# A change to a kernel

A Trainium2 kernel in Tile for eight cores. Each change is traced through the code before it is run; then its result is given, and at the end why.

## The inputs

From the reference program:

~~~python
kernel_name = 'mk_xattn_ffn_d1_seqx_r4_301bf4'
~~~

The reference program's inputs, by name, type and shape, before any split over the cores:

~~~text
x: bfloat16 [4, 512, 512]
ctx_1024: bfloat16 [4, 512, 256]
L0_xattn_Wq: bfloat16 [128, 256]
L0_xattn_bq: bfloat16 [128]
L0_xattn_Wk: bfloat16 [128, 256]
L0_xattn_bk: bfloat16 [128]
L0_ffn_gate_w: bfloat16 [512, 1536]
L0_ffn_up_w: bfloat16 [512, 1536]
L0_ffn_down_w: bfloat16 [1536, 512]
L0_ffn_gate_scale: bfloat16 [1536]
L0_ffn_up_scale: bfloat16 [1536]
L0_ffn_down_scale: bfloat16 [512]
~~~

## The kernel

This version passes the check below.

~~~python
from concourse import mybir
from concourse.libnrt import (
    TRN2_NUM_CORES_PER_NODE,
    PhysicalAddress,
    get_dma_mask_from_physical,
    logical_to_physical_core_id,
)
from concourse.masks import make_identity
BF = mybir.dt.bfloat16
F32 = mybir.dt.float32
U16 = mybir.dt.uint16
ALU = mybir.AluOpType
ACTF = mybir.ActivationFunctionType
AX = mybir.AxisListType
ET = mybir.EngineType
GROUPS = [list(range(8))]
NODE = TRN2_NUM_CORES_PER_NODE
PIECES = [(0, 0, 256), (0, 256, 256), (1, 0, 256), (1, 256, 256)]
def route_to_rank0(arm):
    rank = arm.logical % 8
    phys0 = logical_to_physical_core_id(arm.logical - rank, arm.node_id_4, trn_type="TRN2")
    return rank, PhysicalAddress.from_phys(phys0), get_dma_mask_from_physical(arm.pa.phys, phys0)
def input_shard_spec():
    ab = ("core_a", "core_b")
    return {
        "x": (ab, "hbm", None),
        "ctx_1024": (ab, None, None),
        "L0_ffn_gate_w": (ab, "hbm"),
        "L0_ffn_up_w": (ab, "hbm"),
        "L0_ffn_down_w": (ab, "hbm"),
        "L0_ffn_down_scale": ("hbm",),
    }
def kernel(tc, ins, outs):
    nc = tc.nc
    out = outs[0]
    x_d, ctx_d = ins["x"], ins["ctx_1024"]
    gw_d, uw_d, dw_d = ins["L0_ffn_gate_w"], ins["L0_ffn_up_w"], ins["L0_ffn_down_w"]
    v, a, g, pe = nc.vector, nc.scalar, nc.gpsimd, nc.tensor
    with tc.sbuf_pool(name="sb", bufs=1) as sb, tc.psum_pool(name="ps", bufs=1) as ps, tc.manual_schedule(
        engines={ET.PE, ET.DVE, ET.Activation, ET.Pool, ET.SP}
    ):
        def S(shape, dt, name):
            return sb.tile(shape, dt, name=name)
        def P(shape, dt, tag, bufs):
            return ps.tile(shape, dt, tag=tag, bufs=bufs, name="ps_" + tag)
        ctx_sb = S([128, 4, 256], BF, "ctx_sb")
        wqk_sb = S([128, 2, 256], BF, "wqk_sb")
        bqk = S([1, 2, 128], BF, "bqk")
        ones = S([1, 1], BF, "ones")
        rows = S([24, 128], BF, "rows")
        x_sb = S([128, 2, 512], BF, "x_sb")
        gw = S([128, 768], BF, "gw")
        uw = S([128, 768], BF, "uw")
        dw = S([128, 3, 256], BF, "dw")
        dsc = S([128, 256], BF, "dsc")
        ident = S([128, 128], BF, "ident")
        mhalf = S([128, 1], F32, "mhalf")
        warm = S([128, 512], BF, "warm")
        onesb = S([128, 128], BF, "onesb")
        avg = S([128, 128], BF, "avg")
        one32 = S([1, 1], F32, "one32")
        order = [(0, 0), (1, 0), (0, 1), (1, 1), (0, 2), (1, 2), (2, 0), (2, 1), (2, 2)]
        mine = [[S([128, 256], BF, f"m{w}{c}") for c in range(3)] for w in range(3)]
        allw = [[S([128, 8, 256], BF, f"aw{w}{c}") for c in range(3)] for w in range(3)]
        oall = [S([128, 7, n], BF, f"oa{q}") for q, (_, _, n) in enumerate(PIECES)]
        ob = [S([128, n], BF, f"ob{q}") for q, (_, _, n) in enumerate(PIECES)]
        cc_cm = tc.collective(
            replica_groups=GROUPS,
            sems=9 + len(PIECES),
            shared_outs=[allw[w][c][:] for w, c in order] + [o[:] for o in oall],
        )
        cc = cc_cm.__enter__()
        inc = [0]
        def send(i, dst, src):
            inc[0] = cc.remote_dma_broadcast_einops(dst[:], src[:], remote_sem=cc.sems[i], repeat="R p f -> S p R f")
        def send_w(i):
            w, c = order[i]
            send(i, allw[w][c], mine[w][c])
        ctx_v = ctx_d[0].rearrange("(k p) c -> p k c", p=128)
        rowv = lambda name: ins[name].rearrange("(o d) -> o d", o=1)
        nc.sync.dma_start(out=ctx_sb[:, 0:2, :], in_=ctx_v[:, 0:2, :])
        nc.sync.dma_start(out=wqk_sb[:, 1, :], in_=ins["L0_xattn_Wk"][:, :])
        nc.sync.dma_start(out=ctx_sb[:, 2:4, :], in_=ctx_v[:, 2:4, :])
        nc.sync.dma_start(out=wqk_sb[:, 0, :], in_=ins["L0_xattn_Wq"][:, :])
        nc.sync.dma_start(out=bqk[:, 0, :], in_=rowv("L0_xattn_bq"))
        nc.sync.dma_start(out=gw[:, 0:256], in_=gw_d[:, 0:256])
        for j in range(2):
            nc.sync.dma_start(out=x_sb[:, j, :], in_=x_d[0, j * 128:(j + 1) * 128, :])
        nc.sync.dma_start(out=uw[:, 0:256], in_=uw_d[:, 0:256])
        nc.sync.dma_start(out=gw[:, 256:768], in_=gw_d[:, 256:768])
        nc.sync.dma_start(out=uw[:, 256:768], in_=uw_d[:, 256:768])
        nc.sync.dma_start(out=dw[:], in_=dw_d.rearrange("(k p) c -> p k c", p=128))
        v.memset(warm[:], 0.0)
        v.memset(ones[:], 1.0)
        make_identity(nc, ident[:])
        g.dma_start(out=bqk[:, 1, :], in_=rowv("L0_xattn_bk"))
        g.memset(onesb[:], 1.0)
        g.memset(avg[:], 2.0 ** -9)
        g.memset(one32[:], 1.0)
        g.memset(mhalf[:], -0.5)
        nc.sync.dma_start(out=rows[0:12, :], in_=ins["L0_ffn_gate_scale"].rearrange("(o d) -> o d", d=128))
        nc.sync.dma_start(out=rows[12:24, :], in_=ins["L0_ffn_up_scale"].rearrange("(o d) -> o d", d=128))
        nc.sync.dma_start(
            out=dsc[:], in_=ins["L0_ffn_down_scale"].rearrange("(o d) -> o d", o=1).broadcast_to([128, 256])
        )
        edum = S([1, 1], F32, "edum")
        a.activation(out=edum[:], in_=warm[0:1, 0:1], func=ACTF.Exp)
        def warmup(n, cols=128, tag="x", bufs=4):
            wps = P([128, 512], F32, tag, bufs)
            for _ in range(n):
                pe.matmul(wps[:, 0:cols], lhsT=warm[:, 0:128], rhs=warm[:, 0:cols], start=True, stop=True)
        warmup(4, 512, "i", 5)
        ex = [[S([128, 256], BF, f"ex{w}{c}") for c in range(3)] for w in range(3)]
        def piece(w, c):
            return dw[:, c, :] if w == 2 else (gw, uw)[w][:, c * 256:(c + 1) * 256]
        def quant_mask(w, c):
            v.tensor_scalar(
                out=ex[w][c][:].bitcast(U16), in0=piece(w, c).bitcast(U16), scalar1=0x7F80, scalar2=None,
                op0=ALU.bitwise_and,
            )
        def quant_scale(w, c):
            v.tensor_scalar(out=ex[w][c][:], in0=ex[w][c][:], scalar1=2.0 ** -6, scalar2=24.0, op0=ALU.max, op1=ALU.mult)
        def quant_round(w, c):
            t = sb.tile([128, 256], BF, tag="qt", bufs=3, name="qt")
            g.tensor_tensor(out=t[:], in0=piece(w, c), in1=ex[w][c][:], op=ALU.add)
            g.tensor_tensor(out=mine[w][c][:], in0=t[:], in1=ex[w][c][:], op=ALU.subtract)
            if w < 2:
                send_w(order.index((w, c)))
        st1 = S([128, 2, 6], F32, "st1")
        mv1 = S([128, 2, 2], F32, "mv1")
        ve1 = S([128, 2], F32, "ve1")
        rs1 = S([128, 2], F32, "rs1")
        mhalf2 = S([128, 2], F32, "mhalf2")
        g.memset(mhalf2[:], -0.5)
        ctxT = S([128, 2, 512], BF, "ctxT")
        wT = S([128, 2, 2, 128], BF, "wT")
        qkT = S([128, 2, 512], BF, "qkT")
        bqf = S([128, 2], F32, "bqf")
        copy = lambda eng: v.tensor_copy if eng == 0 else a.copy
        def ctx_T(h, eng):
            p = P([128, 2, 256], BF, "y", 2)
            for nk in range(2):
                for ck in range(2):
                    pe.transpose(p[:, ck, nk * 128:(nk + 1) * 128], ctx_sb[:, 2 * h + nk, ck * 128:(ck + 1) * 128], ident[:])
            copy(eng)(out=ctxT[:, :, h * 256:(h + 1) * 256], in_=p[:])
        def w_T(w, eng):
            p = P([128, 2, 128], BF, "i", 5)
            for ck in range(2):
                pe.transpose(p[:, ck, :], wqk_sb[:, w, ck * 128:(ck + 1) * 128], ident[:])
            copy(eng)(out=wT[:, w, :, :], in_=p[:])
        def proj(w, h):
            p = P([128, 256], F32, "i", 5)
            for ck in range(2):
                pe.matmul(p[:], lhsT=wT[:, w, ck, :], rhs=ctxT[:, ck, h * 256:(h + 1) * 256], start=ck == 0, stop=ck == 1)
            return p
        def proj_ev(p, w, h, eng):
            o = qkT[:, w, h * 256:(h + 1) * 256]
            if eng == 0:
                v.tensor_scalar(out=o, in0=p[:], scalar1=bqf[:, w:w + 1], scalar2=None, op0=ALU.add)
            else:
                a.activation(out=o, in_=p[:], func=ACTF.Identity, bias=bqf[:, w:w + 1])
        ctx_T(0, 0)
        w_T(1, 1)
        ctx_T(1, 0)
        w_T(0, 1)
        quant_mask(0, 0)
        quant_scale(0, 0)
        quant_round(0, 0)
        bps = P([128, 2], F32, "s", 1)
        k0 = proj(1, 0)
        for w in (1, 0):
            pe.matmul(bps[:, w:w + 1], lhsT=bqk[:, w, :], rhs=ones[:], start=True, stop=True)
        v.tensor_copy(out=bqf[:], in_=bps[:])
        for j in range(2):
            v.bn_stats(out=st1[:, j, :], in_=x_sb[:, j, :])
        k1 = proj(1, 1)
        q0 = proj(0, 0)
        q1 = proj(0, 1)
        proj_ev(k0, 1, 0, 1)
        proj_ev(k1, 1, 1, 1)
        proj_ev(q0, 0, 0, 1)
        proj_ev(q1, 0, 1, 1)
        eT = [S([128, 4, 128], BF, f"eT{mt}") for mt in range(4)]
        nmax = [S([128, 1], F32, f"nmax{mt}") for mt in range(4)]
        dmax = [S([128, 128], BF, f"dmax{mt}") for mt in range(4)]
        rs = [S([128, 1], F32, f"rs{mt}") for mt in range(4)]
        xT = S([128, 4, 256], BF, "xT")
        x2T = S([128, 4, 256], BF, "x2T")
        dg1 = S([128, 2, 128], BF, "dg1")
        nmr = S([128, 2], F32, "nmr")
        rb1 = S([128, 256], F32, "rb1")
        sq = S([128, 4, 256], BF, "sq")
        onec = onesb[:, 0:1]
        E, ET_, Y = {}, {}, {}
        def energy(mt):
            E[mt] = P([128, 512], F32, "i", 5)
            pe.matmul(E[mt][:], lhsT=qkT[:, 0, mt * 128:(mt + 1) * 128], rhs=qkT[:, 1, :], start=True, stop=True)
        def rowmax(mt):
            v.tensor_reduce(out=nmax[mt][:], in_=E[mt][:], axis=AX.X, op=ALU.max, negate=True)
        def diag_max(mt):
            v.tensor_scalar(out=dmax[mt][:], in0=ident[:], scalar1=nmax[mt][:], scalar2=None, op0=ALU.mult)
        def energyT(mt):
            p = ET_[mt] = P([128, 4, 128], F32, *(("y", 2) if mt == 0 else ("i", 5)))
            for nk in range(4):
                pe.matmul(
                    p[:, nk, :], lhsT=qkT[:, 1, nk * 128:(nk + 1) * 128], rhs=qkT[:, 0, mt * 128:(mt + 1) * 128],
                    start=nk == 0, stop=False,
                )
        def sub_max(mt):
            d = dmax[mt][:].rearrange("p (o m) -> p o m", o=1).broadcast_to([128, 4, 128])
            pe.matmul(ET_[mt][:], lhsT=onesb[:], rhs=d, start=False, stop=True)
        def expo(mt):
            a.activation(out=eT[mt][:], in_=ET_[mt][:], func=ACTF.Exp)
        def x_T(j, p):
            for hk in range(4):
                pe.transpose(p[:, hk, j * 128:(j + 1) * 128], x_sb[:, j, hk * 128:(hk + 1) * 128], ident[:])
        def x_T_ev(j, p):
            a.copy(out=xT[:, :, j * 128:(j + 1) * 128], in_=p[:, :, j * 128:(j + 1) * 128])
        def xm(mt):
            p = Y[mt] = P([128, 258], F32, *(("y", 2) if mt < 2 else ("i", 5)))
            for nk in range(4):
                pe.matmul(p[:, 256:257], lhsT=eT[mt][:, nk, :], rhs=onec, start=nk == 0, stop=nk == 3)
            for nk in range(4):
                pe.matmul(p[:, 0:256], lhsT=eT[mt][:, nk, :], rhs=xT[:, nk, :], start=nk == 0, stop=nk == 3)
        def recip(mt):
            v.reciprocal(out=rs[mt][:], in_=Y[mt][:, 256:257])
        xms = [sb.tile([128, 256], BF, name=f"xm{mt}") for mt in range(4)]
        def xm_ev(mt):
            v.scalar_tensor_tensor(out=xms[mt][:], in0=Y[mt][:, 0:256], scalar=rs[mt][:], in1=rb1[:], op0=ALU.mult, op1=ALU.mult)
        def add_x(mt):
            v.tensor_tensor(out=x2T[:, mt, :], in0=xms[mt][:], in1=xT[:, mt, :], op=ALU.add)
        fT = S([128, 12, 256], BF, "fT")
        sc = S([128, 24], F32, "sc")
        rb2 = S([128, 256], F32, "rb2")
        xn2T = S([128, 4, 256], BF, "xn2T")
        x2c = S([128, 4, 256], BF, "x2c")
        waited = set()
        psi = {}
        its = [it for c in range(3) for it in (2 * c, 2 * c + 1, 6 + 2 * c, 7 + 2 * c)]
        NMUL = 6
        def need(w, c):
            i = order.index((w, c))
            if i not in waited:
                waited.add(i)
                cc.wait_inc(cc.sems[i], inc[0], acquire=[allw[w][c][:]])
        def part(it, w, hks):
            half, c, o = it // 6, (it % 6) // 2, (it % 2) * 128
            need(w, c)
            if it not in psi:
                psi[it] = [P([128, 2, 256], F32, "i", 5), 0]
            rhs = xn2T if w == 0 and its.index(it) >= NMUL else x2c
            for hk in hks:
                n = psi[it][1]
                psi[it][1] += 1
                pe.matmul(psi[it][0][:, w, :], lhsT=allw[w][c][:, hk * 2 + half, o:o + 128], rhs=rhs[:, hk, :], start=n == 0, stop=n == 7)
        def gate(it):
            s = sb.tile([128, 256], BF, tag="s", bufs=3, name="s")
            src = psi[it][0][:, 0, :]
            if its.index(it) < NMUL:
                gm = sb.tile([128, 256], F32, tag="gm", bufs=3, name="gm")
                v.tensor_tensor(out=gm[:], in0=src, in1=rb2[:], op=ALU.mult)
                src = gm[:]
            a.activation(out=s[:], in_=src, func=ACTF.Silu, scale=sc[:, it:it + 1])
            return s
        def fuse(it, s):
            v.scalar_tensor_tensor(out=fT[:, it, :], in0=psi[it][0][:, 1, :], scalar=sc[:, 12 + it:13 + it], in1=s[:], op0=ALU.mult, op1=ALU.mult)
        mm = P([128, 512], F32, "s", 1)
        energy(0)
        energy(1)
        energyT(0)
        energy(2)
        energy(3)
        for j in range(2):
            v.bn_aggr(out=mv1[:, j, :], in_=st1[:, j, :])
        quant_mask(1, 0)
        v.tensor_scalar(out=ve1[:], in0=mv1[:, :, 1], scalar1=1e-5, scalar2=None, op0=ALU.add)
        quant_scale(1, 0)
        xp = P([128, 4, 256], BF, "y", 2)
        x_T(0, xp)
        x_T(1, xp)
        x_T_ev(0, xp)
        x_T_ev(1, xp)
        g.tensor_tensor(out=rs1[:], in0=ve1[:], in1=mhalf2[:], op=ALU.pow)
        for j in range(2):
            g.tensor_tensor(out=dg1[:, j, :], in0=ident[:], in1=rs1[:, j:j + 1].broadcast_to([128, 128]), op=ALU.mult)
        quant_round(1, 0)
        rowmax(0)
        quant_mask(0, 1)
        diag_max(0)
        energyT(1)
        sub_max(0)
        expo(0)
        rowmax(1)
        v.scalar_tensor_tensor(out=nmr[:], in0=mv1[:, :, 0], scalar=-1.0, in1=rs1[:], op0=ALU.mult, op1=ALU.mult)
        diag_max(1)
        energyT(2)
        sub_max(1)
        expo(1)
        rowmax(2)
        quant_scale(0, 1)
        diag_max(2)
        rowmax(3)
        quant_mask(1, 1)
        diag_max(3)
        quant_round(0, 1)
        energyT(3)
        for j in range(2):
            pe.matmul(mm[:, j * 128:(j + 1) * 128], lhsT=onesb[:], rhs=dg1[:, j, :], start=True, stop=True)
        a.copy(out=rb1[:], in_=mm[:, 0:256])
        xm(0)
        sub_max(2)
        expo(2)
        sub_max(3)
        expo(3)
        quant_scale(1, 1)
        quant_round(1, 1)
        recip(0)
        xm_ev(0)
        xm(1)
        recip(1)
        add_x(0)
        xm_ev(1)
        xm(2)
        recip(2)
        add_x(1)
        xm_ev(2)
        xm(3)
        recip(3)
        add_x(2)
        xm_ev(3)
        quant_mask(0, 2)
        add_x(3)
        sdum = S([128, 1], F32, "sdum")
        a.activation(out=sdum[:], in_=mhalf[:], func=ACTF.Silu)
        mean = P([128, 256], F32, "y", 2)
        for mt in range(4):
            pe.matmul(mean[:], lhsT=avg[:], rhs=x2T[:, mt, :], start=mt == 0, stop=mt == 3)
        for mt in range(4):
            v.tensor_tensor(out=x2c[:, mt, :], in0=x2T[:, mt, :], in1=mean[:], op=ALU.subtract)
            a.activation(out=sq[:, mt, :], in_=x2c[:, mt, :], func=ACTF.Square)
        quant_scale(0, 2)
        quant_round(0, 2)
        quant_mask(1, 2)
        quant_scale(1, 2)
        ms = P([128, 2], F32, "s", 1)
        rs2 = S([128, 2], F32, "rs2")
        dg2 = S([128, 2, 128], BF, "dg2")
        def ln2_var():
            for j in range(2):
                for mt in range(4):
                    pe.matmul(ms[:, j:j + 1], lhsT=sq[:, mt, j * 128:(j + 1) * 128], rhs=avg[:, 0:1], start=mt == 0, stop=mt == 3)
            v.tensor_scalar(out=ve1[:], in0=ms[:], scalar1=1e-5, scalar2=None, op0=ALU.add)
            g.tensor_tensor(out=rs2[:], in0=ve1[:], in1=mhalf2[:], op=ALU.pow)
        def ln2_bcast():
            for j in range(2):
                v.tensor_scalar(out=dg2[:, j, :], in0=ident[:], scalar1=rs2[:, j:j + 1], scalar2=None, op0=ALU.mult)
            rbp = P([128, 256], F32, "s", 1)
            for j in range(2):
                pe.matmul(rbp[:, j * 128:(j + 1) * 128], lhsT=onesb[:], rhs=dg2[:, j, :], start=True, stop=True)
            a.copy(out=rb2[:], in_=rbp[:])
        scp = P([128, 24], BF, "y", 2)
        pe.transpose(scp[:], rows[:], ident[:24, :24])
        v.tensor_copy(out=sc[:], in_=scp[:])
        x2 = S([128, 2, 512], F32, "x2")
        scaled = [S([128, 256], BF, f"md{c}") for c in range(3)]
        def send_down(c):
            v.tensor_tensor(out=scaled[c][:], in0=mine[2][c][:], in1=dsc[:], op=ALU.mult)
            send(6 + c, allw[2][c], scaled[c])
        def down(q):
            j, c0, n = PIECES[q]
            h = c0 // 256
            p = P([128, n], F32, "y", 2)
            for c in range(3):
                need(2, c)
                for t in range(4):
                    pe.matmul(
                        p[:], lhsT=fT[:, 3 * t + c, j * 128:(j + 1) * 128], rhs=allw[2][c][:, 2 * t + h, :],
                        start=c == 0 and t == 0, stop=c == 2 and t == 3,
                    )
            v.scalar_tensor_tensor(out=ob[q][:], in0=p[:], scalar=rs2[:, j:j + 1], in1=x2[:, j, c0:c0 + n], op0=ALU.mult, op1=ALU.add)
        for hk in range(4):
            for n in range(2):
                for w in range(2):
                    part(its[n], w, [hk])
        ln2_var()
        for w in range(2):
            part(its[2], w, range(4))
        x2p = P([128, 2, 512], BF, "y", 2)
        for j in range(2):
            for hk in range(4):
                pe.transpose(x2p[:, j, hk * 128:(hk + 1) * 128], x2T[:, hk, j * 128:(j + 1) * 128], ident[:])
        for w in range(2):
            part(its[3], w, range(4))
        ln2_bcast()
        quant_round(1, 2)
        for hk in range(4):
            g.tensor_tensor(out=xn2T[:, hk, :], in0=x2c[:, hk, :], in1=rb2[:], op=ALU.mult)
        for w in range(2):
            part(its[4], w, range(4))
        pend = gate(its[0])
        for n, it in enumerate(its):
            cur, pend = pend, None
            if n + 1 < 12 and n < 5:
                pend = gate(its[n + 1])
            fuse(it, cur if cur is not None else gate(it))
            if n + 5 < 12:
                part(its[n + 5], 0, range(4))
                part(its[n + 5], 1, range(4))
            if n < 3:
                quant_mask(2, n)
                quant_scale(2, n)
                quant_round(2, n)
            if 1 <= n < 4:
                send_down(n - 1)
            if n in (4, 5):
                a.activation(out=x2[:, n - 4, :], in_=x2p[:, n - 4, :], func=ACTF.Identity, bias=nmr[:, n - 4:n - 3])
        for q in range(len(PIECES)):
            down(q)
        od = out.rearrange("b (s j p) c -> j p (b s) c", s=2, j=2)
        for arm in tc.SwitchCoreId([ET.Pool, ET.SP], n=512):
            rank, to, mask = route_to_rank0(arm)
            if rank:
                for q in range(len(PIECES)):
                    cc.remote_dma(
                        oall[q][:, rank - 1, :], ob[q][:], remote_sem=cc.sems[9 + q],
                        pid=to.pnc, routing_id=to.rid, dma_engine_mask=mask,
                    )
                continue
            arrivals = 0
            for r in range(1, 8):
                src = logical_to_physical_core_id(arm.logical + r, arm.node_id_4, trn_type="TRN2")
                arrivals += bin(get_dma_mask_from_physical(src, arm.pa.phys)).count("1")
            for q, (j, c0, n) in enumerate(PIECES):
                cc.wait_inc(cc.sems[9 + q], arrivals, acquire=[oall[q][:]])
                nc.sync.dma_start(out=od[j, :, 0, c0:c0 + n], in_=ob[q][:])
                nc.sync.dma_start(out=od[j, :, 1:8, c0:c0 + n], in_=oall[q][:])
        cc_cm.__exit__(None, None, None)
~~~

## The check

Each version is built for the chip and then run in the instruction-level simulator with its race detector on. The run must end, and the outputs must be finite and agree with the reference within bounds. A version can fail by a data race, a semaphore race, a deadlock, NaN or inf, wrong values, a read of memory that it has not written, or a refusal by the build. The simulator fills memory that was never written with NaN and refuses most reads of bytes that still belong to an earlier tile. Tile gives a tile its slot at its first write; tiles of one tag take their slots in the order in which the code first writes them, while other ready work may be reordered; a deadlock over slots is found when the kernel is built. The race detector takes semaphore waits and drains, with what follows from them, as order. Queue order serves between TensorE's matmuls and transposes, except in the row-tile case below; on another engine it does not order a compute instruction's write after an earlier compute instruction's read, whatever the distance. It also counts as data races, when nothing orders them, two engines on one PSUM bank and 32-partition quadrant, reads included; two matmuls from different row tiles of one tiling mode into one bank and quadrant; and two Pool instructions in which different Q7 cores both read or both write the same 16 partitions, the cores being counted from each operand's start partition. A wait on an engine's compute instruction covers its earlier compute instructions. Most reads of SBUF or PSUM bytes last written under another tensor's name are refused, padding included.

## Change 1, to the kernel above

~~~diff
--- before.py
+++ after.py
@@ -25,8 +25,8 @@
     return {
         "x": (ab, "hbm", None),
         "ctx_1024": (ab, None, None),
-        "L0_ffn_gate_w": (ab, "hbm"),
-        "L0_ffn_up_w": (ab, "hbm"),
+        "L0_ffn_gate_w": (None, ab),
+        "L0_ffn_up_w": (None, ab),
         "L0_ffn_down_w": (ab, "hbm"),
         "L0_ffn_down_scale": ("hbm",),
     }
@@ -49,8 +49,7 @@
         ones = S([1, 1], BF, "ones")
         rows = S([24, 128], BF, "rows")
         x_sb = S([128, 2, 512], BF, "x_sb")
-        gw = S([128, 768], BF, "gw")
-        uw = S([128, 768], BF, "uw")
+        wsh = S([128, 4, 384], BF, "wsh")
         dw = S([128, 3, 256], BF, "dw")
         dsc = S([128, 256], BF, "dsc")
         ident = S([128, 128], BF, "ident")
@@ -59,23 +58,22 @@
         onesb = S([128, 128], BF, "onesb")
         avg = S([128, 128], BF, "avg")
         one32 = S([1, 1], F32, "one32")
-        order = [(0, 0), (1, 0), (0, 1), (1, 1), (0, 2), (1, 2), (2, 0), (2, 1), (2, 2)]
-        mine = [[S([128, 256], BF, f"m{w}{c}") for c in range(3)] for w in range(3)]
-        allw = [[S([128, 8, 256], BF, f"aw{w}{c}") for c in range(3)] for w in range(3)]
+        order = [(c, h) for c in range(3) for h in range(2)] + [("d", c) for c in range(3)]
+        mine = {k: S([128, 256], BF, f"m{k[0]}{k[1]}") for k in order}
+        allw = {k: S([128, 8, 256], BF, f"aw{k[0]}{k[1]}") for k in order}
         oall = [S([128, 7, n], BF, f"oa{q}") for q, (_, _, n) in enumerate(PIECES)]
         ob = [S([128, n], BF, f"ob{q}") for q, (_, _, n) in enumerate(PIECES)]
         cc_cm = tc.collective(
             replica_groups=GROUPS,
             sems=9 + len(PIECES),
-            shared_outs=[allw[w][c][:] for w, c in order] + [o[:] for o in oall],
+            shared_outs=[allw[k][:] for k in order] + [o[:] for o in oall],
         )
         cc = cc_cm.__enter__()
         inc = [0]
-        def send(i, dst, src):
-            inc[0] = cc.remote_dma_broadcast_einops(dst[:], src[:], remote_sem=cc.sems[i], repeat="R p f -> S p R f")
-        def send_w(i):
-            w, c = order[i]
-            send(i, allw[w][c], mine[w][c])
+        def send(k):
+            inc[0] = cc.remote_dma_broadcast_einops(
+                allw[k][:], mine[k][:], remote_sem=cc.sems[order.index(k)], repeat="R p f -> S p R f"
+            )
         ctx_v = ctx_d[0].rearrange("(k p) c -> p k c", p=128)
         rowv = lambda name: ins[name].rearrange("(o d) -> o d", o=1)
         nc.sync.dma_start(out=ctx_sb[:, 0:2, :], in_=ctx_v[:, 0:2, :])
@@ -83,12 +81,14 @@
         nc.sync.dma_start(out=ctx_sb[:, 2:4, :], in_=ctx_v[:, 2:4, :])
         nc.sync.dma_start(out=wqk_sb[:, 0, :], in_=ins["L0_xattn_Wq"][:, :])
         nc.sync.dma_start(out=bqk[:, 0, :], in_=rowv("L0_xattn_bq"))
-        nc.sync.dma_start(out=gw[:, 0:256], in_=gw_d[:, 0:256])
+        def load_w(c0, c1):
+            for arm in tc.SwitchCoreId([ET.SP], n=128):
+                src = uw_d if arm.logical % 2 else gw_d
+                nc.sync.dma_start(out=wsh[:, :, c0:c1], in_=src[:, c0:c1].rearrange("(h p) c -> p h c", p=128))
+        load_w(0, 128)
         for j in range(2):
             nc.sync.dma_start(out=x_sb[:, j, :], in_=x_d[0, j * 128:(j + 1) * 128, :])
-        nc.sync.dma_start(out=uw[:, 0:256], in_=uw_d[:, 0:256])
-        nc.sync.dma_start(out=gw[:, 256:768], in_=gw_d[:, 256:768])
-        nc.sync.dma_start(out=uw[:, 256:768], in_=uw_d[:, 256:768])
+        load_w(128, 384)
         nc.sync.dma_start(out=dw[:], in_=dw_d.rearrange("(k p) c -> p k c", p=128))
         v.memset(warm[:], 0.0)
         v.memset(ones[:], 1.0)
@@ -110,22 +110,48 @@
             for _ in range(n):
                 pe.matmul(wps[:, 0:cols], lhsT=warm[:, 0:128], rhs=warm[:, 0:cols], start=True, stop=True)
         warmup(4, 512, "i", 5)
-        ex = [[S([128, 256], BF, f"ex{w}{c}") for c in range(3)] for w in range(3)]
-        def piece(w, c):
-            return dw[:, c, :] if w == 2 else (gw, uw)[w][:, c * 256:(c + 1) * 256]
-        def quant_mask(w, c):
-            v.tensor_scalar(
-                out=ex[w][c][:].bitcast(U16), in0=piece(w, c).bitcast(U16), scalar1=0x7F80, scalar2=None,
-                op0=ALU.bitwise_and,
+        ex = [S([128, 512], BF, f"ex{c}") for c in range(3)]
+        dex = S([128, 768], BF, "dex")
+        qw = [S([128, 512], BF, f"qw{c}") for c in range(3)]
+        qd = [S([128, 256], BF, f"qd{c}") for c in range(3)]
+        dwf = dw[:].rearrange("p k c -> p (k c)")
+        h4 = lambda ap: ap.rearrange("p (h k) -> p h k", k=128)
+        def mask(out, w):
+            v.tensor_scalar(out=out.bitcast(U16), in0=w.bitcast(U16), scalar1=0x7F80, scalar2=None, op0=ALU.bitwise_and)
+        def scale(e):
+            v.tensor_scalar(out=e, in0=e, scalar1=2.0 ** -6, scalar2=24.0, op0=ALU.max, op1=ALU.mult)
+        def quant_mask(c):
+            mask(h4(ex[c][:]), wsh[:, :, c * 128:(c + 1) * 128])
+        def quant_scale(c):
+            scale(ex[c][:])
+        def round_add(eng, c, h):
+            t = sb.tile([128, 256], BF, tag="qt", bufs=4, name="qt")
+            hs = slice(h * 256, (h + 1) * 256)
+            eng.tensor_tensor(out=h4(t[:]), in0=wsh[:, 2 * h:2 * h + 2, c * 128:(c + 1) * 128], in1=h4(ex[c][:, hs]), op=ALU.add)
+            return t
+        def round_sub(eng, c, h, t):
+            hs = slice(h * 256, (h + 1) * 256)
+            eng.tensor_tensor(out=qw[c][:, hs], in0=t[:], in1=ex[c][:, hs], op=ALU.subtract)
+        def quant_round(c):
+            for h in range(2):
+                round_sub(g, c, h, round_add(g, c, h))
+        def col_mean(c, p):
+            for hk in range(4):
+                pe.matmul(p, lhsT=avg[:], rhs=qw[c][:, hk * 128:(hk + 1) * 128], start=hk == 0, stop=hk == 3)
+        def send_centred(c, h, p):
+            v.tensor_tensor(
+                out=h4(mine[c, h][:]), in0=h4(qw[c][:, h * 256:(h + 1) * 256]),
+                in1=p.rearrange("p (o k) -> p o k", o=1).broadcast_to([128, 2, 128]), op=ALU.subtract,
             )
-        def quant_scale(w, c):
-            v.tensor_scalar(out=ex[w][c][:], in0=ex[w][c][:], scalar1=2.0 ** -6, scalar2=24.0, op0=ALU.max, op1=ALU.mult)
-        def quant_round(w, c):
-            t = sb.tile([128, 256], BF, tag="qt", bufs=3, name="qt")
-            g.tensor_tensor(out=t[:], in0=piece(w, c), in1=ex[w][c][:], op=ALU.add)
-            g.tensor_tensor(out=mine[w][c][:], in0=t[:], in1=ex[w][c][:], op=ALU.subtract)
-            if w < 2:
-                send_w(order.index((w, c)))
+            send((c, h))
+        def down_round(c):
+            t = sb.tile([128, 256], BF, tag="qt", bufs=4, name="qt")
+            e = dex[:, c * 256:(c + 1) * 256]
+            g.tensor_tensor(out=t[:], in0=dw[:, c, :], in1=e, op=ALU.add)
+            g.tensor_tensor(out=qd[c][:], in0=t[:], in1=e, op=ALU.subtract)
+        def send_down(c):
+            v.tensor_tensor(out=mine["d", c][:], in0=qd[c][:], in1=dsc[:], op=ALU.mult)
+            send(("d", c))
         st1 = S([128, 2, 6], F32, "st1")
         mv1 = S([128, 2, 2], F32, "mv1")
         ve1 = S([128, 2], F32, "ve1")
@@ -163,16 +189,19 @@
         w_T(1, 1)
         ctx_T(1, 0)
         w_T(0, 1)
-        quant_mask(0, 0)
-        quant_scale(0, 0)
-        quant_round(0, 0)
+        quant_mask(0)
         bps = P([128, 2], F32, "s", 1)
         k0 = proj(1, 0)
         for w in (1, 0):
             pe.matmul(bps[:, w:w + 1], lhsT=bqk[:, w, :], rhs=ones[:], start=True, stop=True)
         v.tensor_copy(out=bqf[:], in_=bps[:])
-        for j in range(2):
-            v.bn_stats(out=st1[:, j, :], in_=x_sb[:, j, :])
+        quant_scale(0)
+        tA = round_add(g, 0, 0)
+        round_sub(g, 0, 0, tA)
+        tB = round_add(v, 0, 1)
+        v.bn_stats(out=st1[:, 0, :], in_=x_sb[:, 0, :])
+        round_sub(v, 0, 1, tB)
+        v.bn_stats(out=st1[:, 1, :], in_=x_sb[:, 1, :])
         k1 = proj(1, 1)
         q0 = proj(0, 0)
         q1 = proj(0, 1)
@@ -199,6 +228,8 @@
             v.tensor_reduce(out=nmax[mt][:], in_=E[mt][:], axis=AX.X, op=ALU.max, negate=True)
         def diag_max(mt):
             v.tensor_scalar(out=dmax[mt][:], in0=ident[:], scalar1=nmax[mt][:], scalar2=None, op0=ALU.mult)
+        def shift():
+            v.scalar_tensor_tensor(out=nmr[:], in0=mv1[:, :, 0], scalar=-1.0, in1=rs1[:], op0=ALU.mult, op1=ALU.mult)
         def energyT(mt):
             p = ET_[mt] = P([128, 4, 128], F32, *(("y", 2) if mt == 0 else ("i", 5)))
             for nk in range(4):
@@ -233,26 +264,26 @@
         sc = S([128, 24], F32, "sc")
         rb2 = S([128, 256], F32, "rb2")
         xn2T = S([128, 4, 256], BF, "xn2T")
-        x2c = S([128, 4, 256], BF, "x2c")
         waited = set()
         psi = {}
-        its = [it for c in range(3) for it in (2 * c, 2 * c + 1, 6 + 2 * c, 7 + 2 * c)]
-        NMUL = 6
-        def need(w, c):
-            i = order.index((w, c))
-            if i not in waited:
-                waited.add(i)
-                cc.wait_inc(cc.sems[i], inc[0], acquire=[allw[w][c][:]])
-        def part(it, w, hks):
-            half, c, o = it // 6, (it % 6) // 2, (it % 2) * 128
-            need(w, c)
+        its = [3 * t + c for c in range(3) for t in range(4)]
+        NMUL = 8
+        def need(k):
+            if k not in waited:
+                waited.add(k)
+                cc.wait_inc(cc.sems[order.index(k)], inc[0], acquire=[allw[k][:]])
+        def part(n, w, hks):
+            c, t = n // 4, n % 4
+            it = its[n]
             if it not in psi:
-                psi[it] = [P([128, 2, 256], F32, "i", 5), 0]
-            rhs = xn2T if w == 0 and its.index(it) >= NMUL else x2c
+                psi[it] = [P([128, 2, 256], F32, *(("y", 2) if n == 5 else ("i", 5))), 0]
+            rhs = xn2T if w == 0 and n >= NMUL else x2T
             for hk in hks:
-                n = psi[it][1]
+                need((c, hk // 2))
+                k = psi[it][1]
                 psi[it][1] += 1
-                pe.matmul(psi[it][0][:, w, :], lhsT=allw[w][c][:, hk * 2 + half, o:o + 128], rhs=rhs[:, hk, :], start=n == 0, stop=n == 7)
+                o = (hk % 2) * 128
+                pe.matmul(psi[it][0][:, w, :], lhsT=allw[c, hk // 2][:, 2 * t + w, o:o + 128], rhs=rhs[:, hk, :], start=k == 0, stop=k == 7)
         def gate(it):
             s = sb.tile([128, 256], BF, tag="s", bufs=3, name="s")
             src = psi[it][0][:, 0, :]
@@ -265,155 +296,153 @@
         def fuse(it, s):
             v.scalar_tensor_tensor(out=fT[:, it, :], in0=psi[it][0][:, 1, :], scalar=sc[:, 12 + it:13 + it], in1=s[:], op0=ALU.mult, op1=ALU.mult)
         mm = P([128, 512], F32, "s", 1)
+        cm = [mm[:, 256:384], mm[:, 384:512], mm[:, 0:128]]
+        xp = P([128, 4, 256], BF, "y", 2)
+        x_T(0, xp)
+        x_T(1, xp)
         energy(0)
         energy(1)
         energyT(0)
         energy(2)
         energy(3)
-        for j in range(2):
-            v.bn_aggr(out=mv1[:, j, :], in_=st1[:, j, :])
-        quant_mask(1, 0)
-        v.tensor_scalar(out=ve1[:], in0=mv1[:, :, 1], scalar1=1e-5, scalar2=None, op0=ALU.add)
-        quant_scale(1, 0)
-        xp = P([128, 4, 256], BF, "y", 2)
-        x_T(0, xp)
-        x_T(1, xp)
+        col_mean(0, cm[0])
+        energyT(1)
         x_T_ev(0, xp)
         x_T_ev(1, xp)
-        g.tensor_tensor(out=rs1[:], in0=ve1[:], in1=mhalf2[:], op=ALU.pow)
-        for j in range(2):
-            g.tensor_tensor(out=dg1[:, j, :], in0=ident[:], in1=rs1[:, j:j + 1].broadcast_to([128, 128]), op=ALU.mult)
-        quant_round(1, 0)
         rowmax(0)
-        quant_mask(0, 1)
+        for j in range(2):
+            v.bn_aggr(out=mv1[:, j, :], in_=st1[:, j, :])
         diag_max(0)
-        energyT(1)
         sub_max(0)
         expo(0)
+        v.tensor_scalar(out=ve1[:], in0=mv1[:, :, 1], scalar1=1e-5, scalar2=None, op0=ALU.add)
+        g.tensor_tensor(out=rs1[:], in0=ve1[:], in1=mhalf2[:], op=ALU.pow)
+        for j in range(2):
+            g.tensor_tensor(out=dg1[:, j, :], in0=ident[:], in1=rs1[:, j:j + 1].broadcast_to([128, 128]), op=ALU.mult)
         rowmax(1)
-        v.scalar_tensor_tensor(out=nmr[:], in0=mv1[:, :, 0], scalar=-1.0, in1=rs1[:], op0=ALU.mult, op1=ALU.mult)
+        send_centred(0, 0, cm[0])
         diag_max(1)
         energyT(2)
         sub_max(1)
         expo(1)
         rowmax(2)
-        quant_scale(0, 1)
+        send_centred(0, 1, cm[0])
         diag_max(2)
-        rowmax(3)
-        quant_mask(1, 1)
-        diag_max(3)
-        quant_round(0, 1)
         energyT(3)
+        sub_max(2)
         for j in range(2):
             pe.matmul(mm[:, j * 128:(j + 1) * 128], lhsT=onesb[:], rhs=dg1[:, j, :], start=True, stop=True)
         a.copy(out=rb1[:], in_=mm[:, 0:256])
+        expo(2)
         xm(0)
-        sub_max(2)
-        expo(2)
+        xm(1)
+        rowmax(3)
+        quant_mask(1)
+        diag_max(3)
         sub_max(3)
         expo(3)
-        quant_scale(1, 1)
-        quant_round(1, 1)
+        quant_scale(1)
+        quant_round(1)
         recip(0)
         xm_ev(0)
-        xm(1)
+        xm(2)
         recip(1)
         add_x(0)
         xm_ev(1)
-        xm(2)
         recip(2)
         add_x(1)
+        for n in range(2):
+            for w in range(2):
+                part(n, w, [0])
+        xm(3)
+        col_mean(1, cm[1])
         xm_ev(2)
-        xm(3)
         recip(3)
         add_x(2)
         xm_ev(3)
-        quant_mask(0, 2)
+        send_centred(1, 0, cm[1])
         add_x(3)
+        quant_mask(2)
+        quant_scale(2)
+        quant_round(2)
         sdum = S([128, 1], F32, "sdum")
         a.activation(out=sdum[:], in_=mhalf[:], func=ACTF.Silu)
-        mean = P([128, 256], F32, "y", 2)
-        for mt in range(4):
-            pe.matmul(mean[:], lhsT=avg[:], rhs=x2T[:, mt, :], start=mt == 0, stop=mt == 3)
-        for mt in range(4):
-            v.tensor_tensor(out=x2c[:, mt, :], in0=x2T[:, mt, :], in1=mean[:], op=ALU.subtract)
-            a.activation(out=sq[:, mt, :], in_=x2c[:, mt, :], func=ACTF.Square)
-        quant_scale(0, 2)
-        quant_round(0, 2)
-        quant_mask(1, 2)
-        quant_scale(1, 2)
-        ms = P([128, 2], F32, "s", 1)
+        for w in range(2):
+            part(2, w, [0])
+        for hk in (1, 2):
+            for n in range(3):
+                for w in range(2):
+                    part(n, w, [hk])
+        scp = P([128, 24], BF, "y", 2)
+        pe.transpose(scp[:], rows[:], ident[:24, :24])
+        x2p = P([128, 2, 512], BF, "y", 2)
+        for j in range(2):
+            for hk in range(4):
+                pe.transpose(x2p[:, j, hk * 128:(hk + 1) * 128], x2T[:, hk, j * 128:(j + 1) * 128], ident[:])
+        for n in range(3):
+            for w in range(2):
+                part(n, w, [3])
+        st2 = S([128, 2, 6], F32, "st2")
+        mv2 = S([128, 2, 2], F32, "mv2")
         rs2 = S([128, 2], F32, "rs2")
         dg2 = S([128, 2, 128], BF, "dg2")
-        def ln2_var():
-            for j in range(2):
-                for mt in range(4):
-                    pe.matmul(ms[:, j:j + 1], lhsT=sq[:, mt, j * 128:(j + 1) * 128], rhs=avg[:, 0:1], start=mt == 0, stop=mt == 3)
-            v.tensor_scalar(out=ve1[:], in0=ms[:], scalar1=1e-5, scalar2=None, op0=ALU.add)
-            g.tensor_tensor(out=rs2[:], in0=ve1[:], in1=mhalf2[:], op=ALU.pow)
-        def ln2_bcast():
-            for j in range(2):
-                v.tensor_scalar(out=dg2[:, j, :], in0=ident[:], scalar1=rs2[:, j:j + 1], scalar2=None, op0=ALU.mult)
-            rbp = P([128, 256], F32, "s", 1)
-            for j in range(2):
-                pe.matmul(rbp[:, j * 128:(j + 1) * 128], lhsT=onesb[:], rhs=dg2[:, j, :], start=True, stop=True)
-            a.copy(out=rb2[:], in_=rbp[:])
-        scp = P([128, 24], BF, "y", 2)
-        pe.transpose(scp[:], rows[:], ident[:24, :24])
+        for j in range(2):
+            v.bn_stats(out=st2[:, j, :], in_=x2p[:, j, :])
+        for j in range(2):
+            v.bn_aggr(out=mv2[:, j, :], in_=st2[:, j, :])
+        send_centred(1, 1, cm[1])
+        v.tensor_scalar(out=ve1[:], in0=mv2[:, :, 1], scalar1=1e-5, scalar2=None, op0=ALU.add)
+        g.tensor_tensor(out=rs2[:], in0=ve1[:], in1=mhalf2[:], op=ALU.pow)
+        shift()
         v.tensor_copy(out=sc[:], in_=scp[:])
+        mask(dex[:], dwf)
+        scale(dex[:])
+        for w in range(2):
+            part(3, w, range(4))
+        col_mean(2, cm[2])
+        for h in range(2):
+            send_centred(2, h, cm[2])
+        for w in range(2):
+            part(4, w, range(4))
+        for j in range(2):
+            v.tensor_scalar(out=dg2[:, j, :], in0=ident[:], scalar1=rs2[:, j:j + 1], scalar2=None, op0=ALU.mult)
+        rbp = P([128, 256], F32, "s", 1)
+        for j in range(2):
+            pe.matmul(rbp[:, j * 128:(j + 1) * 128], lhsT=onesb[:], rhs=dg2[:, j, :], start=True, stop=True)
+        a.copy(out=rb2[:], in_=rbp[:])
+        down_round(0)
+        for hk in range(4):
+            g.tensor_tensor(out=xn2T[:, hk, :], in0=x2T[:, hk, :], in1=rb2[:], op=ALU.mult)
         x2 = S([128, 2, 512], F32, "x2")
-        scaled = [S([128, 256], BF, f"md{c}") for c in range(3)]
-        def send_down(c):
-            v.tensor_tensor(out=scaled[c][:], in0=mine[2][c][:], in1=dsc[:], op=ALU.mult)
-            send(6 + c, allw[2][c], scaled[c])
+        for w in range(2):
+            part(5, w, range(4))
         def down(q):
             j, c0, n = PIECES[q]
             h = c0 // 256
             p = P([128, n], F32, "y", 2)
             for c in range(3):
-                need(2, c)
+                need(("d", c))
                 for t in range(4):
                     pe.matmul(
-                        p[:], lhsT=fT[:, 3 * t + c, j * 128:(j + 1) * 128], rhs=allw[2][c][:, 2 * t + h, :],
+                        p[:], lhsT=fT[:, 3 * t + c, j * 128:(j + 1) * 128], rhs=allw["d", c][:, 2 * t + h, :],
                         start=c == 0 and t == 0, stop=c == 2 and t == 3,
                     )
             v.scalar_tensor_tensor(out=ob[q][:], in0=p[:], scalar=rs2[:, j:j + 1], in1=x2[:, j, c0:c0 + n], op0=ALU.mult, op1=ALU.add)
-        for hk in range(4):
-            for n in range(2):
-                for w in range(2):
-                    part(its[n], w, [hk])
-        ln2_var()
-        for w in range(2):
-            part(its[2], w, range(4))
-        x2p = P([128, 2, 512], BF, "y", 2)
-        for j in range(2):
-            for hk in range(4):
-                pe.transpose(x2p[:, j, hk * 128:(hk + 1) * 128], x2T[:, hk, j * 128:(j + 1) * 128], ident[:])
-        for w in range(2):
-            part(its[3], w, range(4))
-        ln2_bcast()
-        quant_round(1, 2)
-        for hk in range(4):
-            g.tensor_tensor(out=xn2T[:, hk, :], in0=x2c[:, hk, :], in1=rb2[:], op=ALU.mult)
-        for w in range(2):
-            part(its[4], w, range(4))
         pend = gate(its[0])
         for n, it in enumerate(its):
             cur, pend = pend, None
-            if n + 1 < 12 and n < 5:
+            if n + 1 < NMUL:
                 pend = gate(its[n + 1])
             fuse(it, cur if cur is not None else gate(it))
-            if n + 5 < 12:
-                part(its[n + 5], 0, range(4))
-                part(its[n + 5], 1, range(4))
-            if n < 3:
-                quant_mask(2, n)
-                quant_scale(2, n)
-                quant_round(2, n)
-            if 1 <= n < 4:
-                send_down(n - 1)
-            if n in (4, 5):
-                a.activation(out=x2[:, n - 4, :], in_=x2p[:, n - 4, :], func=ACTF.Identity, bias=nmr[:, n - 4:n - 3])
+            if n + 6 < 12:
+                for w in range(2):
+                    part(n + 6, w, range(4))
+            if n in (1, 2):
+                down_round(n)
+            if 2 <= n < 5:
+                send_down(n - 2)
+            if n in (6, 7):
+                a.activation(out=x2[:, n - 6, :], in_=x2p[:, n - 6, :], func=ACTF.Identity, bias=nmr[:, n - 6:n - 5])
         for q in range(len(PIECES)):
             down(q)
         od = out.rearrange("b (s j p) c -> j p (b s) c", s=2, j=2)
~~~

### Trace

1. Hunks in order.
 - Spec: gate and up weights become `(None, ab)`.
 - `gw`/`uw` become `wsh [128,4,384]`. `order`, `mine`, `allw` are keyed `(c,h)` and `("d",c)`; nine semaphores stay.
 - `load_w` puts the weight loads in a `SwitchCoreId([ET.SP], n=128)`.
 - Quantiser rewritten: `ex`, `dex`, `qw`, `qd`, tag `qt` with 4 bufs, `col_mean`, `send_centred`.
 - The start of the stream splits piece 0 between Pool and DVE.
 - `shift()` becomes a function. `x2c` goes; `its`, `NMUL` and `part` change, and one psi moves to tag "y".
 - The middle is reordered, with `cm` slices of `mm` (tag "s") and x_T moved before the energies.
 - LN2 variance comes from `bn_stats` on `x2p`; `ms` and `mean` go.
 - The loop has lookahead 6, and down rounding and sends are shifted.

2. Do shard shapes and rank indices agree? The old `[128,768]` under `(ab,"hbm")` implies a [512,1536] weight, so `(None, ab)` gives [512,384]. Old reads `hk * 2 + half` and unchanged `2 * t + h` show rank = 2·ab + hbm. `arm.logical % 2` picks up on odd ranks, and `part` reads slot `2 * t + w`, where w=1 is up. `"(h p) c -> p h c"` puts row h·128+p in block h, which matches `x2T[:, hk, :]`. For n=5, c=1 and t=1, so it=4; global columns 384+128=512=4·128, which matches `sc[:, 4]`. For n=11, c=2, t=3, it=11. The indices agree.

3. Are the two `load_w` calls complete writes of `wsh`? Columns 0:128 and 128:384 over all four blocks are written on every arm. `quant_mask(0)` reads 0:128; pieces 1 and 2 read the rest. What n=128 means is not on the page; the arm body only uses `arm.logical`, and both parities load the same shape. How a reader outside waits on a DMA inside an arm is the builder's work; each arm issues exactly one DMA per call, so counts do not differ between arms.

4. Is the arithmetic the same? `avg` is 2^-9, and `col_mean` sums 4 matmuls of 128 rows, giving a mean over 512. `send_centred` subtracts it from all blocks, so x2T·(W−mean) equals (x2T−mean)·W. For n<8 gate is multiplied by `rb2`; for n≥8 its rhs is `xn2T = x2T*rb2`. Up stays unnormalised, and `down` applies `rs2`. The variance from `bn_stats` of the transposed `x2T` replaces the mean of squares; `x2p[:, j, :]` holds token j·128+p, as `rs2[:, j]` needs. Additional rounding of centred weights to bf16 is about 2^-9 relative, comparable with the rest.

5. Are the new operands legal? `send_centred` has one PSUM input and one SBUF input on DVE, with a bf16 SBUF output. Pool operands `wsh`, `ex`, `t`, `qw`, `x2T`, `rb2` are all SBUF. `bn_stats` takes a bf16 PSUM read, which the Trainium skill's PSUM page allows for VectorE. No narrow engine write into PSUM appears.

6. Accumulation bits in `mm`: can a start flag break an open group? `col_mean(0)` runs four adjacent matmuls at columns 256:384 and finishes. The two `dg1` matmuls at 0:256 each start and stop. `col_mean(1)` at 384:512 and `col_mean(2)` at 0:128 also run unbroken. The flag clears bits and not data, as the PSUM page states, so `cm[0]` would survive. In a psi bank, w=0 starts at k=0, and w=1 first writes with clear bits and overwrites; the last is k=7. For n=0 the sequence hk 0,1,2,3 times w gives k 0..7. Closed.

7. Can two engines meet on the `mm` bank? DVE reads `cm[0]`; then the `dg1` matmuls write, ACT reads 0:256, PE writes `cm[1]`, DVE reads it. Each change of engine is a same-tile bank dependency that Tile serialises. ACT's `rb1` copy and DVE's `cm[1]` read have the PE write between them. `rbp` takes the "s" slot after `send_centred(2, 1)`, which precedes it in DVE order and does not depend on it.

8. Tag "y", two slots. First writes: ctx0, ctx1, `xp`, ET0, Y0, Y1, `scp`, `x2p`, psi of n=5, then four downs. Y0 takes a slot freed by `x_T_ev` and Y1 the one freed by `expo(0)`, both issued earlier. `scp` follows `xm_ev(0)` and `x2p` follows `xm_ev(1)`. The n=5 psi needs `v.tensor_copy(out=sc[:], in_=scp[:])`, which for its data waits only on earlier PE work. Downs need `x2p` freed at n=6,7 and the psi freed at n=5. No cycle.

9. Tag "i", five slots. First writes: warm, wT1, wT0, k0, k1, q0, q1, E0..E3, ET1, ET2, ET3, Y2, psi0, psi1, Y3, psi2, psi3, psi4, psi6... Does Y3 between psi1 and psi2 hurt? At psi2 the live ones are Y2, psi0, psi1, Y3, psi2. psi3 and psi4 then take the slots of Y2 and Y3, freed by `xm_ev(2)` and `xm_ev(3)`. A strict rotation would give psi4 the slot of psi0, whose gate needs `rb2`, made from matmuls later on PE; but slots come from a free pool, so the freed Y3 slot serves.

10. The loop: n=0 fuses psi0 and `part(6)` takes its slot; likewise to n=4, `part(10)`. At n=5, `fuse` frees a "y" slot, not an "i" one, while `part(11)` wants "i" with psi6..psi10 live. Is that a deadlock? PE must wait for `fuse(its[6])`, written later in the code, on DVE. DVE's work up to there is gate(7)'s multiply, needing psi7 (written at n=1) and `rb2`, then `fuse(6)` with an `s` from ACT made from psi6. Neither DVE, ACT nor Pool work before that point reads psi11. The sends are over at n=4. So PE only stalls, and the release arrives: a delay, not a cycle.

11. Cross-core waits. PE's first `need((0, 0))` follows `send_centred(0, 0)` in code; `(0,1)` at hk=2 is sent before it. `part(4)` needs `(1,0)` and `(1,1)`, both sent earlier. `part(8)` at n=2 needs `(2,*)`, sent before the loop. Downs follow `send_down` at n=2..4, with `qd` rounded before the loop and at n=1,2. `col_mean(1)` sits behind the `(0,0)` wait on PE, but no core's `(0,0)` send needs it. Each key has its own semaphore, one send, and one wait with `inc[0]`.

12. Reads without a writer? `x2` is written at n=6,7 before downs; `nmr` by `shift()` before; `dex` before `down_round(0)`; `tB` by DVE before `round_sub`. `sq` is allocated and never touched, so nothing reads it. Tag `s` has two live of three, `gm` likewise. `ve1` is rewritten after Pool's first power; Tile tracks that write-after-read.

13. Weighing: no certain fault. The riskiest new access is psi11's first write, waiting for a slot released by a later-coded instruction; `fuse(it, cur if cur is not None else gate(it))` at n=6 closes it because it depends on nothing after it. Second is the load inside the core switch, whose synchronisation is unseen. The forecast is a pass, with a slot deadlock as the main alternative.

Verdict before the run: it passes the check (chance of passing: 75 in 100).

### Result

The version deadlocked.

~~~text
concourse.bass_interp.DeadlockException: Deadlock detected!
Tile rs1_516 (needed by I-643, InstReciprocal from kernel.py::257) is waiting for a slot of tag 'rs1' (without tag= or offset=, a tile's tag is its name) of pool 'sb' (bufs=1); all of that tag's slots are held by rs1_446.
If the tiles on a line above must be live at the same time, raise bufs= for their tag or give some of them another tag.
Core 0, ins I-644, InstTensorTensor from kernel.py::262 deadlocked waiting for instruction I-643, InstReciprocal from kernel.py::257 to start in instruction I-644
Core 0, ins I-645, InstTensorScalarPtr from kernel.py::260 deadlocked waiting for instruction I-643, InstReciprocal from kernel.py::257 to complete in instruction I-645
Core 0, ins I-645, InstTensorScalarPtr from kernel.py::260 deadlocked waiting for instruction I-644, InstTensorTensor from kernel.py::262 to start in instruction I-645
Core 0, ins I-646, InstReciprocal from kernel.py::257 deadlocked waiting for instruction I-645, InstTensorScalarPtr from kernel.py::260 to start in instruction I-646
Core 0, ins I-647, InstTensorTensor from kernel.py::262 deadlocked waiting for instruction I-645, InstTensorScalarPtr from kernel.py::260 to complete in instruction I-647
Core 0, ins I-647, InstTensorTensor from kernel.py::262 deadlocked waiting for instruction I-646, InstReciprocal from kernel.py::257 to start in instruction I-647
Core 0, ins I-650, InstMatmult from kernel.py::286 deadlocked waiting for instruction I-644, InstTensorTensor from kernel.py::262 to complete in instruction I-650
Core 0, ins I-651, InstMatmult from kernel.py::286 deadlocked waiting for instruction I-644, InstTensorTensor from kernel.py::262 to complete in instruction I-651
Core 0, ins I-651, InstMatmult from kernel.py::286 deadlocked waiting for instruction I-650, InstMatmult from kernel.py::286 to start in instruction I-651
Core 0, ins I-653, InstMatmult from kernel.py::286 deadlocked waiting
~~~

## Trying a fix

The message says that tile rs1_516, needed by reciprocal I-643, waits for the one slot of tag 'rs1', held by rs1_446. A name is a tag here, and the code makes two tiles "rs1": the LN1 scale `rs1`, and `rs[1]` from `f"rs{mt}"`. I-643 is `recip(1)`. The last reader of the scale is the product into `nmr`. Before the change it stood ahead of `recip(1)`; now `shift()` is called after `send_centred(1, 1, cm[1])`, later on the same DVE queue. So the release waits behind the instruction that needs it. I-644 to I-647, and the matmuls I-650 and I-651, follow; the message is cut there. The repair can separate the tags. Renaming the list keeps the moved `shift()` and also parts `rs[2]` from the LN2 `rs2`.

~~~diff
--- before.py
+++ after.py
@@ -213,5 +213,5 @@
         nmax = [S([128, 1], F32, f"nmax{mt}") for mt in range(4)]
         dmax = [S([128, 128], BF, f"dmax{mt}") for mt in range(4)]
-        rs = [S([128, 1], F32, f"rs{mt}") for mt in range(4)]
+        rs = [S([128, 1], F32, f"rcp{mt}") for mt in range(4)]
         xT = S([128, 4, 256], BF, "xT")
         x2T = S([128, 4, 256], BF, "x2T")
~~~

With names rcp0 to rcp3, `recip(1)` has its own slot, so DVE reaches `shift()`, and the scale stays live until then. No printed tile uses those names. The two added slots are small beside the SBUF space. What the first fault may have hidden is the psi11 slot released only by `fuse` at n=6, the loads inside the core switch, or an error in values; the order recounted for the PSUM tags shows no further cycle, so a pass is likely. Chance of passing: 84 in 100.

The patched version passed the check.

The pass confirms the name clash and shows that no second fault that the check reports stood behind it; the psi11 slot and the loads inside the core switch did not fail the check. The patched version was not run on a chip. The patch cures the fault by giving the two tiles separate slots, and it gives up only the space of two small tiles. Calling `shift()` before `recip(1)` is another place to mend, but no run tested it.

## Why change 1 failed

A tile made without `tag=` or `offset=` has its name as its tag, as the message states. With `bufs=1`, two tiles of one name must therefore not be live together: the last read of the first has to come before the first write of the second. Here DVE's stream was not reordered to bring that about: in the message I-644 waits for I-643 to start, I-645 for I-644 and I-646 for I-645. The kernel before the change had both names too, but wrote `nmr` right after `rowmax(1)`, so the slot was free in time.

On a chip. The build stops while the instructions are being ordered, so no program exists and nothing reaches a chip.

The trace in hindsight. Step 12 fell short: it says "`nmr` by `shift()` before", checking `shift()` only as a writer of `nmr`. Step 1 had listed the new function, yet no step followed its read of `rs1`, now moved past `recip(1)`. Steps 8 to 10 counted slots for PSUM tags; in SBUF only `s` and `gm` were counted. The printed `"rs1"`, `f"rs{mt}"` and `bufs=1` showed the clash, and the order of `recip(1)` and `shift()` closed the cycle. The name `rs2` clashed likewise, but its list tile is last read by `xm_ev(2)`, before the norm's write, so it did not block.

Step 13's "no certain fault" is therefore false. Its main alternative, a slot deadlock at psi11, is not the cause: those lines also stand in the patched version, which passed.

To carry over. When a change moves the last read of a `bufs=1` tile later, expand every formatted tile name and look for another tile with the same name whose first write now comes before that read, either on the same engine or among the instructions that the read waits for.
